# A change to a kernel

A Trainium2 kernel in raw Bass. Each change is traced through the code before it is run; then its result is given, and at the end why.

## The inputs

From the reference program:

~~~python
kernel_name = 'mk_perceiver_d2_seqx_r8_3d9806'
~~~

The reference program's inputs, by name, type and shape:

~~~text
x: float32 [32, 32, 128]
ctx_1024: float32 [32, 257, 128]
L0_attn_Wk: float32 [128, 128]
L0_attn_Wv: float32 [128, 128]
L0_attn_Wr: float32 [128, 128]
L0_attn_Wo: float32 [128, 128]
L0_attn_time_decay: float32 [128]
L0_attn_time_first: float32 [128]
L0_attn_time_mix_key: float32 [128]
L0_attn_time_mix_value: float32 [128]
L0_attn_time_mix_receptance: float32 [128]
L0_ffn_shared_up: float32 [512, 128]
L0_ffn_shared_gate: float32 [512, 128]
L0_ffn_shared_down: float32 [128, 512]
L0_ffn_routed_up: float32 [7, 512, 128]
L0_ffn_routed_gate: float32 [7, 512, 128]
L0_ffn_routed_down: float32 [7, 128, 512]
L0_ffn_router_w: float32 [7, 128]
L1_xattn_w1: float32 [128, 512]
L1_xattn_b1: float32 [512]
L1_xattn_w2: float32 [512, 128]
L1_xattn_b2: float32 [128]
L1_xattn_g1: float32 [128]
L1_xattn_beta1: float32 [128]
L1_xattn_g2: float32 [128]
L1_xattn_beta2: float32 [128]
L1_xattn_g3: float32 [128]
L1_xattn_beta3: float32 [128]
L1_attn_Wq: float32 [128, 128]
L1_attn_bq: float32 [128]
L1_attn_Wk: float32 [128, 128]
L1_attn_bk: float32 [128]
L1_attn_Wv: float32 [128, 128]
L1_attn_bv: float32 [128]
L1_attn_Wo: float32 [128, 128]
L1_attn_bo: float32 [128]
L1_attn_Whel: float32 [16, 64, 8]
L1_attn_bhel: float32 [16, 64]
L1_ffn_gate: float32 [128, 16]
L1_ffn_W1: float32 [16, 128, 256]
L1_ffn_b1: float32 [16, 256]
L1_ffn_W2: float32 [16, 256, 128]
L1_ffn_b2: float32 [16, 128]
~~~

## The kernel

This version passes the check below. Parts that the changes do not touch are left out, as marked.

~~~python
import math
from contextlib import ExitStack
import concourse.bass as bass
from concourse import mybir
F32 = mybir.dt.float32
F32R = mybir.dt.float32r
BF16 = mybir.dt.bfloat16
I32 = mybir.dt.int32
ALU = mybir.AluOpType
ACT = mybir.ActivationFunctionType
AX = mybir.AxisListType
P = 128
NSEQ, T, D = 32, 32, 128
NT = NSEQ * T // P
HT = NT // 2
# ... lines 16 to 18 left out
S = 257
EPS = 1e-5
# ... lines 21 to 30 left out
MATS = [("Wk", D), ("Wv", D), ("Wr", D), ("Wo", D), ("router", NE0 - 1), ("dw1", FFD), ("dw2", FFD),
        ("WqE", D), ("WkE", D), ("WvT", D), ("WoT", D), ("Whel", NH // 2 * 2 * P), ("WqD", 4 * P), ("WkD", 4 * P),
        ("gate", NE1)]
ROWS = [("g1", D), ("be1", D), ("g2", D), ("be2", D), ("g3", D), ("be3", D), ("b2", D), ("bv", D), ("bo", D)]
CONSTS = [("ident", P), ("causal", P), ("seq4", SPT), ("slot4", SPT * HD), ("biaslo", 1), ("maskA", 1), ("maskB", 1),
# ... lines 36 to 46 left out
def build(nc, d):
    with ExitStack() as ctx:
        def sb(name, shape, dt=F32):
            return ctx.enter_context(nc.sbuf_tensor(name, shape, dt))
        def sem(name):
            return ctx.enter_context(nc.semaphore(name))
        turn = [ctx.enter_context(nc.psum_tensor(f"turn{k}", [P, 512], F32)) for k in range(2)]
        pair = [ctx.enter_context(nc.psum_tensor(f"pair{k}", [P, 2, 512], F32)) for k in range(3)]
        bank = [turn[k][:, :] for k in range(2)] + [pair[k][:, j, :] for k in range(3) for j in range(2)]
# ... lines 56 to 64 left out
        X = sb("X", [P, NT, D])
        Y = sb("Y", [P, NT, D])
        Y2b = sb("Y2b", [P, NT * D + 8])
        Y2 = Y2b[:, 0:NT * D].rearrange("p (t h) -> p t h", t=NT)
        YT = sb("YT", [P, NT * P])
        st = sb("st", [P, NT, 6])
        mv = sb("mv", [P, NT, 2])
        ve, ry, rt = sb("ve", [P, NT]), sb("ry", [P, NT]), sb("rt", [P, NT])
# ... lines 73 to 100 left out
        def slot(k, n=1):
            return work[:, k * HN:(k + n) * HN]
        def vcol(name, k=0, n=1):
            return vec[:, VEC_AT[name][0] + k:VEC_AT[name][0] + k + n]
        def mcol(name, k=0, n=None):
            a, w = MAT_AT[name]
            return mat[:, a + k:a + k + (w if n is None else n)]
        def rcol(name):
            return row[:, ROW_AT[name][0]:ROW_AT[name][0] + D]
        def ccol(name):
            return con[:, CON_AT[name][0]:CON_AT[name][0] + CON_AT[name][1]]
        def half(buf, h):
            return buf[:, h * HT:(h + 1) * HT, :].rearrange("p t h -> p (t h)")
# ... lines 114 to 117 left out
        ident = ccol("ident")
        cprobs = lambda t: work[:, t * 260:t * 260 + S]
        cpT = lambda t: work[:, 2200 + t * 256:2200 + (t + 1) * 256]
        rmix = lambda h, g: slot(3 * h + g)
        rexp = lambda h, k: slot(6 + 4 * h + k)
        mo, tdt = slot(15), slot(16)
# ... lines 124 to 128 left out
        act_out = [slot(1), slot(2)]
        moe_copy = lambda h: slot(5 + h)
        g3f = arena_r[0:3 * NE1, 18 * HN:20 * HN]
        mb2_parts = [arena_r[0:3 * NE1, 20 * HN + k * D:20 * HN + (k + 1) * D] for k in range(2)]
        sprob, spT, smask = (lambda h: slot(11 + h)), (lambda h: slot(13 + h)), (lambda h: slot(15 + h))
        hid = lambda h: slot(4 * h, 4)
# ... lines 135 to 146 left out
        sq = lambda m: slot(4 + 2 * (m % 2), 2)
        n2 = lambda m: slot(8 + m % 2)
        sx, ex, ets = (lambda u: slot(10 + u % 2)), (lambda u: slot(12 + u % 2)), (lambda u: slot(14 + u % 2))
        oT = lambda h: slot(16)
        hsum, hm = (lambda u: hstat[:, 16 * (u % 2):16 * (u % 2) + 16]), hstat[:, 32:48]
        vb_at = [Y2b[:, 0:HN], wraw[:, 0:HN], arena[:, 30 * HN:31 * HN], arena[:, 31 * HN:32 * HN],
                 Y2b[:, HN:2 * HN], wraw[:, HN:2 * HN], wraw[:, 2 * HN:3 * HN], slot(17)]
# ... lines 154 to 158 left out
        HEL_HI = 11
        def whel(b, par):
            buf, b = (wh[0], b) if b < HEL_HI else (wl[0], b - HEL_HI)
            at = b * P + T * (1 - par)
            return buf[:, at:at + P]
        first_pair = arena[:, 26 * HN:28 * HN]
        def parts_of(w):
            return gpart[:, 0:NT * 3 * w].rearrange("p (t n) -> p t n", t=NT)
        x_loaded, con_loaded, par_loaded, zl_loaded = sem("x_loaded"), sem("con_loaded"), sem("par_loaded"), sem("zl_loaded")
        zT_loaded, z_loaded = ([sem(f"{n}_loaded{t}") for t in range(NT)] for n in ("zT", "z"))
        rw_loaded = sem("rw_loaded")
        z_turned, z_copied = sem("z_turned"), sem("z_copied")
        TURN_AT = [(2, 3), (6, 7)]
        dve_step, act_step, pool_step = sem("dve_step"), sem("act_step"), sem("pool_step")
        const_ready = sem("const_ready")
        eps_ready, n_var, n_inv = sem("eps_ready"), sem("n_var"), sem("n_inv")
        tok_ready = sem("tok_ready")
        tr_done = sem("tr_done")
        feat_ready = sem("feat_ready")
        y_hi, y_lo, y_lo2 = sem("y_hi"), sem("y_lo"), sem("y_lo2")
        c_scores, c_max, c_probs, c_key, c_ptr, c_pT, c_out, c_x = (
            sem("c_" + n) for n in ("scores", "max", "probs", "key", "ptr", "pT", "out", "x"))
        r_decay = sem("r_decay")
        r_omt, r_w, r_kvr, r_er, r_arg, r_relu, r_exp, r_rw, r_out = (
            sem("r_" + n) for n in ("omt", "w", "kvr", "er", "arg", "relu", "exp", "rw", "out"))
        m_logits, m_shift, m_exp, m_parts, m_gT, m_g3, m_gf, m_b2 = (
            sem("m_" + n) for n in ("logits", "shift", "exp", "parts", "gT", "g3", "gf", "b2"))
        LOGITS, MIXED_OUT = [bank[0], bank[6]], [bank[2], bank[6]]
# ... lines 187 to 192 stand in the diff
        h_s, h_sxa, h_sxd, h_sub, h_exp, h_sum, h_et, h_ets, h_pv, h_o, h_out, h_x = (
            sem("h_" + n) for n in ("s", "sxa", "sxd", "sub", "exp", "sum", "et", "ets", "pv", "o", "out", "x"))
        moe = [{n: sem(f"moe{k}_{n}") for n in (
            "wload", "whi", "wsplit", "gbc", "xcm", "xch", "xcp", "gate", "mm", "act", "mul", "hi", "prod", "down",
            "copied", "back", "x")} for k in range(2)]
        stored = sem("stored")
        NF0, NF1 = FF0 // P, FF1 // P
        STEPS0 = [(k, h, f) for k in range(2) for h in range(2) for f in range(NF0)]
        STEPS1 = [(k, h, f) for k in range(4) for h in range(2) for f in range(NF1)]
        GBC0, GATE0, UP0 = bank[0], bank[2], [bank[3], bank[4], bank[5], bank[1]]
        UP1 = bank[2:6]
        BACK = [bank[0], bank[3]]
        LAST0, LAST1 = ((len(s) - n - 1, len(s) - 1) for s, n in ((STEPS0, NF0), (STEPS1, NF1)))
        FREE0 = {"mul": 2, "prod": 4, "down": 2, "xcm": 2, "mm": 2 * NF0, "act": 1}
        FREE1 = {"mul": 2 * NF1, "prod": 4, "down": 4, "act": 4}
        SUMMED = [[len(s) * (n - 1) + at + 1 + free["down"] for at in last]
                  for s, n, last, free in ((STEPS0, NE0 // 2, LAST0, FREE0), (STEPS1, NE1 // 4, LAST1, FREE1))]
        WC = FF0
        WCH0, WCH1 = W0C // WC, W1C // WC
        ph4 = [b[:, 0:HN] for b in ph] + [b[:, W1C:W1C + HN] for b in wh]
        pl4 = [b[:, 0:HN] for b in pl] + [b[:, W1C:W1C + HN] for b in wl]
        def bodies(eng, n, body, peeled=0):
            for i in range(peeled):
# ... lines 216 to 223 left out
        def _(sp):
            xv = d["x"].rearrange("(t p) h -> p t h", p=P)
            sp.dma_start(X[:, :, :], xv).then_inc(x_loaded, 16)
# ... lines 227 to 253 left out
            for s in range(4):
                j, k = s // 2, s % 2
                for g in range(4):
                    pr = 2 * g + k
                    hd = 2 * pr + j
                    to = slice(64 * j + T, 64 * j + 2 * T)
# ... lines 260 to 278 left out
            for h in range(2):
                sp.wait_ge(moe[1]["x"], h + 1)
                sp.dma_start(ov[:, h * HT:(h + 1) * HT, :], X[:, h * HT:(h + 1) * HT, :]).then_inc(stored, 16)
            sp.wait_ge(stored, 32)
        @block.tensor
        def _(pe):
            turns = [0]
            def turn4(src):
                n = turns[0]
                turns[0] += 1
                pe.wait_ge(tok_ready, n + 1)
                if n >= 2:
                    pe.wait_ge(feat_ready, n - 1)
                for i in range(HT):
                    last = pe.transpose(blk(bank[n % 2], i), src(i), ident)
# ... lines 294 to 299 left out
            def cross(call, between=None):
# ... lines 301 to 312 left out
                def turn_probs(t):
# ... lines 314 to 318 left out
                    for c in range(2):
                        last = pe.transpose(blk(b, c), blk(cprobs(t), c), ident)
# ... lines 321 to 347 left out
            def logits(name, ne, call, tiles):
                for t in tiles:
                    last = pe.matmul(LOGITS[call][:, t * NE1:t * NE1 + ne], blk(YT, t), mcol(name), start=True, stop=True)
# ... lines 351 to 358 left out
            def turn_back(m, h):
                pe.wait_ge(m["copied"], h + 1)
                for i in range(HT):
                    last = pe.transpose(blk(BACK[h], i), blk(moe_copy(h), i), ident)
# ... lines 363 to 367 left out
            def moe0():
# ... lines 369 to 376 left out
                def gate(i, q):
                    k, h, f = STEPS0[q % len(STEPS0)]
                    pe.wait_ge(m["act"], len(STEPS0) * i + q + FREE0["act"])
                    a, cols = slice(f * P, (f + 1) * P), slice(h * HN, (h + 1) * HN)
                    mm3(GATE0, wh[k][:, a], wl[k][:, a], yTh[:, cols], yTl[:, cols], True, True)\
                        .then_inc(m["gate"], 1)
                def value(q, xh, xl):
                    k, h, f = STEPS0[q % len(STEPS0)]
                    b = slice(FF0 + f * P, FF0 + (f + 1) * P)
                    mm3(UP0[q % 4], wh[k][:, b], wl[k][:, b], xh, xl, True, True).then_inc(m["mm"], 1)
                def shared_value(q):
                    cols = slice(STEPS0[q][1] * HN, (STEPS0[q][1] + 1) * HN)
# ... lines 389 to 404 left out
                def down(i, q, whole):
# ... lines 406 to 408 left out
                    c = slice(2 * FF0 + f * P, 2 * FF0 + (f + 1) * P)
# ... lines 410 to 421 left out
                def first_values():
                    pe.sem_inc(m["mm"], FREE0["mm"])
                    pe.sem_inc(m["down"], FREE0["down"])
# ... lines 425 to 441 left out
            def moe1():
                m = moe[1]
                pe.sem_inc(m["down"], FREE1["down"])
# ... lines 445 to 451 left out
                def up(i, q):
                    k, h, f = STEPS1[q % len(STEPS1)]
                    base = len(STEPS1) * i
                    cols = slice(h * HN, (h + 1) * HN)
# ... lines 456 to 458 left out
                    a = slice((k % 2) * 2 * FF1 + f * P, (k % 2) * 2 * FF1 + (f + 1) * P)
                    mm3(UP1[q % 4], wh[1 - k // 2][:, a], wl[1 - k // 2][:, a], yTh[:, cols], yTl[:, cols], True, True)\
                        .then_inc(m["mm"], 1)
                def down(i, q, whole):
                    k, h, f = STEPS1[q]
                    pe.wait_ge(m["prod"], len(STEPS1) * i + q + 1 + FREE1["prod"])
                    c = slice((k % 2) * 2 * FF1 + FF1 + f * P, (k % 2) * 2 * FF1 + FF1 + (f + 1) * P)
# ... lines 466 to 495 left out
            def turn_rows(t):
                pe.wait_ge(zT_loaded[t], 16)
                for k in range(2):
                    for i in range(4):
                        b, c = SPT * t + 2 * k + i // 2, i % 2
                        last = pe.transpose(blk(bank[TURN_AT[t][k]], i), zT[:, b, c * P:(c + 1) * P], ident)
# ... lines 502 to 506 left out
            for h in range(2):
                n = turn4(lambda i: Y[:, h * HT + i, :])
# ... lines 509 to 517 left out
            n = turn4(lambda i: Y[:, i, :])
# ... lines 519 to 521 left out
            n = turn4(lambda i: Y[:, HT + i, :])
# ... lines 523 to 532 left out
            for h in range(2):
                if h == 1:
                    idle(7, 7)
                pe.wait_ge(r_rw, h + 1)
                for i in range(HT):
                    last = pe.matmul(blk(MIXED_OUT[h], i), blk(rw(h), i), mcol("Wo"), start=True, stop=True)
                last.then_inc(r_out, 1)
                if h == 1:
                    first_values()
                idle((19, 8)[h], 7)
                n = turn4(lambda i: Y[:, h * HT + i, :])
                idle(2, 7)
                pe.wait_ge(feat_ready, n)
                logits("router", NE0 - 1, 0, range(h * HT, (h + 1) * HT))
            first_gates()
            turn_gates(3 * NE0, 0)
            main()
            for h in range(2):
                idle((7, 5)[h], 5)
                n = turn4(lambda i: Y[:, h * HT + i, :])
                idle(2, 5)
                pe.wait_ge(feat_ready, n)
                for i in range(HT):
                    y = blk(yt(h), i)
# ... lines 557 to 562 stand in the diff
                pe.wait_ge(feat_ready, n)
                for i in range(HT):
                    last = pe.matmul(blk(bank[6 + h], i), blk(spT(h), i), Y[:, h * HT + i, :], start=True, stop=True)
                last.then_inc(a_out, 1)
            def turn_half(h):
                return turn4(lambda i: Y2[:, h * HT + i, :])
            def other_turns(t):
                if t == 2:
                    pe.wait_ge(feat_ready, turn_half(1))
                if t == NT:
                    idle(16, 2)
                    turn_half(0)
            idle(18, 5)
            n = turn_half(0)
            idle(2, 5)
            pe.wait_ge(feat_ready, n)
            cross(1, other_turns)
            for h in range(2):
                if h == 1:
                    turn_half(1)
                pe.wait_ge(feat_ready, 13 + h)
                for f in range(FFD // P):
                    u = h * (FFD // P) + f
# ... lines 586 to 589 left out
                    pe.matmul(bank[2 + u % 2], blk(mcol("dw1"), f), yt(h), start=True, stop=True).then_inc(f_h, 1)
                pe.wait_ge(f_relu, (h + 1) * (FFD // P))
                pe.wait_ge(c_pT, 2 * NT)
                for i in range(HT):
                    for f in range(FFD // P):
                        last = pe.matmul(blk(bank[4 + h], i), blk(hid(h), f * HT + i), blk(mcol("dw2"), f),
                                         start=f == 0, stop=f == FFD // P - 1)
                last.then_inc(f_out, 1)
            def dots(u, w):
                h, g = HEL[u]
                cols = slice(h * HN, (h + 1) * HN)
# ... lines 601 to 629 left out
            def score(u, p):
# ... lines 631 to 639 left out
                for i in range(2):
                    cols = slice((2 * p + i) * P, (2 * p + i + 1) * P)
                    for k in range(2):
                        for j in range(2):
                            o = pair[2][:, j, (2 * i + k) * P:(2 * i + k + 1) * P]
                            rows = slice(64 * j, 64 * j + 64)
                            pe.matmul(o, rot(4 * u + k)[rows, cols], rot(4 * u + 2 + k)[rows, cols],
                                      start=True, stop=False, skip_group_check=True)
                        for j in range(2):
                            o = pair[2][:, j, (2 * i + k) * P:(2 * i + k + 1) * P]
                            rows = slice(64 * j, 64 * j + 64)
# ... lines 651 to 653 left out
            def turn_weights(u):
# ... lines 655 to 660 left out
                for i in range(HT):
                    last = pe.transpose(blk(bank[0], i), blk(ex(u), i), ident)
# ... lines 663 to 675 left out
            def values(t, b):
                by_slot = mcol("WvT").rearrange("p (g s x) -> p s g x", g=4, s=4)
# ... lines 678 to 683 left out
            def turn_results(h):
                if h == 0:
                    pe.wait_ge(h_ets, 5)
                turn4(lambda i: Y[:, h * HT + i, :])
            def project_out(h):
# ... lines 689 to 691 left out
                for i in range(HT):
                    last = pe.matmul(blk(bank[1], i), blk(oT(h), i), mcol("WoT"), start=True, stop=True)
                last.then_inc(h_out, 1)
            n = turn4(lambda i: Y[:, i, :])
# ... lines 696 to 704 left out
            for u in range(len(HEL) + 2):
# ... lines 706 to 721 left out
                if u == 1:
                    pe.wait_ge(h_dk, 3)
                    turn4(lambda i: Y[:, HT + i, :])
# ... lines 725 to 735 left out
            for h in range(2):
# ... lines 737 to 739 left out
                n = turn4(lambda i: Y[:, h * HT + i, :])
# ... lines 741 to 745 left out
        def _(act):
            count = {"turn": 0, "step": 0, "norm": 0}
            def step(ins):
                count["step"] += 1
                ins.then_inc(act_step, 1)
                act.wait_ge(act_step, count["step"])
            def copy_turned(dst):
# ... lines 753 to 755 left out
                act.activation(dst, bank[n % 2], ACT.Copy).then_inc(feat_ready, 1)
            def inverse_std(*halves):
                hs = slice(halves[0] * HT, (halves[-1] + 1) * HT)
                count["norm"] += 1
                act.wait_ge(n_var, count["norm"])
                step(act.activation(ry[:, hs], mv[:, hs, 1], ACT.Ln, bias=eps[:, :]))
                act.activation(ry[:, hs], ry[:, hs], ACT.Exp, scale=-0.5).then_inc(n_inv, 1)
            def round_turned(h):
                act.wait_ge(feat_ready, count["turn"])
                c = slice(h * HN, (h + 1) * HN)
                act.activation(yTh[:, c], YT[:, c], ACT.Copy).then_inc(y_hi, 1)
            def weights_hi(m, load, k, c, free):
# ... lines 768 to 770 left out
                cols = slice(c * WC, (c + 1) * WC)
                act.activation(wh[k][:, cols], wraw[:, cols], ACT.Copy).then_inc(m["whi"], 1)
# ... lines 773 to 777 left out
            def copy_rows(t):
                for k in range(2):
                    act.wait_ge(z_turned, 2 * t + k + 1)
                    act.activation(rows_of(t, k), bank[TURN_AT[t][k]], ACT.Copy).then_inc(z_copied, 1)
# ... lines 782 to 795 left out
            for g, (w, mix) in enumerate((("Wk", "tmk"), ("Wv", "tmv"), ("Wr", "tmr"))):
                act.activation(mix_w(0, g), mcol(w), ACT.Copy, scale=vcol(mix)).then_inc(r_w, 1)
                act.activation(mix_w(1, g), mcol(w), ACT.Copy, scale=omt[:, g:g + 1]).then_inc(r_w, 1)
# ... lines 799 to 822 left out
            def copy_sum(m, h):
                act.wait_ge(m["down"], SUMMED[m is moe[1]][h])
                act.activation(moe_copy(h), bank[6 + h], ACT.Copy).then_inc(m["copied"], 1)
            def body0(i, last):
# ... lines 827 to 834 left out
                for q in range(len(STEPS0)):
# ... lines 836 to 841 left out
                    if f == 1 and not (last and un == 3) and not (peeled and un == 0):
                        act.wait_ge(m["xcm"], 4 * i + un + FREE0["xcm"])
                        act.wait_ge(m["mm"], NF0 * (4 * i + un) + FREE0["mm"])
                        act.activation(xch[(un + 1) % 2][:, :], GBC0, ACT.Copy).then_inc(m["xch"], 1)
                    c = q % (2 * NF0) - 2
                    if 0 <= c < WCH0 and not (last and k == 1):
                        weights_hi(m, 2 * i + k + 1, (k + 1) % 2, c, 2 * NF0 * (2 * i + k) + FREE0["down"])
                    act.wait_ge(m["mul"], base + q + 1 + FREE0["mul"])
                    act.wait_ge(m["down"], base + q + FREE0["down"] - 1)
                    if last and q == len(STEPS0) - 1:
                        act.preload_act_table_set(LN_EXP)
                    act.activation(ph[q % 2][:, :], UP0[q % 4], ACT.Copy).then_inc(m["hi"], 1)
                    if last and q == len(STEPS0) - NF0:
                        copy_sum(m, 0)
            m = moe[0]
            act.sem_inc(m["act"], FREE0["act"])
            act.preload_act_table(ACT.Silu)
            bodies(act, NE0 // 2, body0, 1)
            copy_sum(m, 1)
            for h in range(2):
                inverse_std(h)
                copy_turned(yt(h))
            for h in range(2):
                act.wait_ge(a_masked, h + 1)
                for i in range(HT):
                    t = h * HT + i
                    last = act.activation(blk(sprob(h), i), blk(smask(h), i), ACT.Exp, bias=nmx[:, t:t + 1],
                                          scale=scale, accum_out=ssum[:, t:t + 1])
# ... lines 870 to 875 stand in the diff
            inverse_std(1)
            for t in range(NT):
                act.wait_ge(c_max, t + 1)
                act.activation(cprobs(t), bank[2 + t % 2][:, 0:S], ACT.Exp, bias=nmx[:, t:t + 1], scale=scale,
                               accum_out=ssum[:, t:t + 1]).then_inc(c_probs, 1)
                if t == 2:
                    copy_turned(yt(1))
            inverse_std(0)
            for h in range(2):
                copy_turned(yt(h))
                act.wait_ge(c_key, 2 * NT)
                for f in range(FFD // P):
                    u = h * (FFD // P) + f
                    act.wait_ge(f_h, u + 1)
                    act.activation(hid(h)[:, f * HN:(f + 1) * HN], bank[2 + u % 2], ACT.Relu,
                                   bias=vcol("db1", f)).then_inc(f_relu, 1)
                    if f == 0:
                        inverse_std(1 - h)
            def squares(m):
                if m >= 2:
                    act.wait_ge(h_n2, m - 1)
                for j in range(2):
                    n = 2 * m + j
# ... lines 899 to 904 left out
            def extract(u, p):
# ... lines 906 to 908 left out
                for j in (2, 3):
                    rows = slice(T * j, T * j + T)
                    last = act.activation(own_scores(u, p, rows), own_banks(rows), ACT.Copy)
# ... lines 912 to 933 left out
            for u in range(len(HEL) + 2):
# ... lines 935 to 949 left out
                if u >= 2:
# ... lines 951 to 953 left out
                    act.activation(ets(u - 2), bank[0], ACT.Copy).then_inc(h_ets, 1)
# ... lines 955 to 971 left out
            act.sem_inc(m["act"], FREE1["act"])
# ... lines 973 to 987 left out
            def body1(i, last):
                m, base = moe[1], len(STEPS1) * i
                for q in range(len(STEPS1)):
                    act.wait_ge(m["mul"], base + q + 1 + FREE1["mul"])
                    act.wait_ge(m["down"], base + q - 3 + FREE1["down"])
                    act.activation(ph4[q % 4], UP1[q % 4], ACT.Copy).then_inc(m["hi"], 1)
# ... lines 994 to 997 left out
            for h in range(2):
                act.wait_ge(m_g3, 3 + h)
                c = slice(h * HN, (h + 1) * HN)
                act.activation(g3f[:, c], g3b[0:3 * NE1, c], ACT.Copy).then_inc(m_gf, 1)
# ... lines 1002 to 1005 left out
        def _(pool):
# ... lines 1007 to 1009 left out
            pool.memset(eps[:, :], EPS).then_inc(eps_ready, 1)
            pool.memset(ck[:, :], LN2 * 10)
            pool.memset(hc[:, :], 0.0)
            pool.memset(mcol("Whel"), 0.0).then_inc(h_zero, 1)
            pool.wait_ge(con_loaded, 16)
            pool.tensor_copy(identb[:, :], ident)
# ... lines 1016 to 1022 left out
            pool.tensor_tensor(omt[:, :], omt[:, :], vcol("tmk", 0, 3), ALU.subtract).then_inc(r_omt, 1)
            pool.wait_ge(par_loaded, 4 * 16)
            pool.sem_inc(const_ready, 1)
            def y_rest(h, n):
                pool.wait_ge(y_hi, n)
                c = slice(h * HN, (h + 1) * HN)
                pool.tensor_tensor(yTl[:, c], YT[:, c], yTh[:, c].bitcast(F32), ALU.subtract).then_inc(y_lo, 1)
            def weights_lo(m, nch, load, k):
                for c in range(nch):
                    cols = slice(c * WC, (c + 1) * WC)
                    pool.wait_ge(m["whi"], nch * load + c + 1)
                    pool.tensor_tensor(wl[k][:, cols], wraw[:, cols], wh[k][:, cols].bitcast(F32), ALU.subtract)\
# ... lines 1035 to 1043 left out
            pool.wait_ge(tok_ready, 8)
# ... lines 1045 to 1051 left out
            pool.tensor_scalar(hc[:, 0:8], hc[:, 0:8], m_bias, None, ALU.add).then_inc(pool_step, 1)
            pool.wait_ge(strips_loaded, 64 * 16)
            whole = HEL_HI * P + T
            parts = [(wh[0][:, 0:whole], mcol("Whel", 0, whole)), (wl[0][:, 0:5 * P], mcol("Whel", HEL_HI * P, 5 * P))]
            for w, raw in parts:
                pool.tensor_scalar(w, raw, m_third, None, ALU.mult).then_inc(pool_step, 1)
            pool.wait_ge(pool_step, 4)
            pool.tensor_scalar(hc[:, 8:16], hc[:, 0:8], m_second, None, ALU.mult)
            pool.tensor_scalar(hc[:, 24:28], hc[:, 4:8], m_even, None, ALU.mult)
            strips = [(xch[0][:, :], xcl[0][:, :], mcol("WqD")), (xch[1][:, :], xcl[1][:, :], mcol("WkD"))]
# ... lines 1062 to 1064 left out
            for w, raw in parts:
                pool.tensor_tensor(w, raw, w.bitcast(F32), ALU.subtract)
            for hi, lo, w in strips:
                last = pool.tensor_tensor(lo, w, hi.bitcast(F32), ALU.subtract)
            last.then_inc(h_w, 1)
            def stack_q(u):
                pool.wait_ge(h_dq, u + 1)
                s = two_rows(stack(u, 0))
                pool.tensor_tensor(s, by_parity(dot_q(u)), s.bitcast(F32), ALU.subtract).then_inc(h_qs, 1)
            def add_squares(m):
# ... lines 1075 to 1078 left out
                pool.tensor_tensor(n2(m).rearrange("p (j m) -> p j m", j=2), s4[:, :, 0], s4[:, :, 1], ALU.add)\
                    .then_inc(h_n2, 1)
            def pair_hi(src, k, c):
                cols = slice(c * WC, (c + 1) * WC)
                own_wait(pool)
                pool.tensor_copy(wh[1 - k][:, cols], src[:, cols]).then_inc(moe[1]["whi"], 1)
            def pair_lo(src, load, k, c):
                cols = slice(c * WC, (c + 1) * WC)
                pool.wait_ge(moe[1]["whi"], WCH1 * load + c + 1)
                pool.tensor_tensor(wl[1 - k][:, cols], src[:, cols], wh[1 - k][:, cols].bitcast(F32), ALU.subtract)\
# ... lines 1089 to 1092 left out
            pool.tensor_tensor(mb2_parts[1], mb2[:, :], mb2_parts[0].bitcast(F32), ALU.subtract).then_inc(m_b2, 1)
# ... lines 1094 to 1121 left out
        def _(dve):
            count = {"step": 0, "norm": 0}
            def step(ins):
                count["step"] += 1
                ins.then_inc(dve_step, 1)
                dve.wait_ge(dve_step, count["step"])
            def statistics(halves, src):
                ts = range(halves[0] * HT, (halves[-1] + 1) * HT)
                for t in ts:
                    last = dve.bn_stats(st[:, t, :], src[:, t, :])
                step(last)
                for t in ts:
                    last = dve.bn_aggr(mv[:, t, :], st[:, t, :])
                count["norm"] += 1
                last.then_inc(n_var, 1)
                return count["norm"]
            def layernorm(halves, src, dst, after=None):
                normal(halves, src, dst, statistics(halves, src), after)
            def normal(halves, src, dst, n, after=None):
                hs = slice(halves[0] * HT, (halves[-1] + 1) * HT)
                dve.wait_ge(n_var, n)
                v, r, w = ve[:, hs], ry[:, hs], rt[:, hs]
                step(dve.tensor_scalar(v, mv[:, hs, 1], EPS, None, ALU.add))
                dve.wait_ge(n_inv, n)
                step(dve.tensor_tensor(w, r, r, ALU.mult))
                step(dve.scalar_tensor_tensor(w, w, -0.5, v, ALU.mult, ALU.mult))
                step(dve.scalar_tensor_tensor(r, w, 1.5, r, ALU.add, ALU.mult))
                for h in halves:
                    for t in range(h * HT, (h + 1) * HT):
                        last = dve.tensor_scalar(dst[:, t, :], src[:, t, :], mv[:, t, 0:1], ry[:, t:t + 1],
                                                 ALU.subtract, ALU.mult)
                    if after is None:
                        last.then_inc(tok_ready, 1)
# ... lines 1155 to 1166 stand in the diff
                    step(dve.tensor_reduce(nmx[:, t:t + 1], bank[2 + t % 2][:, 0:S], AX.X, ALU.max))
                    dve.tensor_scalar(nmx[:, t:t + 1], nmx[:, t:t + 1], -float(D) ** -0.5, None, ALU.mult)\
                        .then_inc(c_max, 1)
                def last_key(t):
                    v, weight = (X, Y2)[call][:, t, :], cprobs(t)[:, S - 1:S]
                    if call == 1:
                        step(dve.reciprocal(ssum[:, t:t + 1], ssum[:, t:t + 1]))
                        step(dve.tensor_tensor(pkey[:, t:t + 1], weight, ssum[:, t:t + 1], ALU.mult))
                        weight = pkey[:, t:t + 1]
                    dve.scalar_tensor_tensor(v, zkey[:, t, :], weight, v, ALU.mult, ALU.add).then_inc(c_key, 1)
                def result(t):
                    dve.wait_ge(c_key, NT * call + t + 1)
                    dve.wait_ge(c_out, NT * call + t + 1)
                    o = bank[6 + t % 2]
                    if call == 0:
                        dve.tensor_tensor(X[:, t, :], o[:, 0:D], X[:, t, :], ALU.add).then_inc(c_x, 1)
                    else:
                        dve.scalar_tensor_tensor(Y2[:, t, :], o[:, 0:D], ssum[:, t:t + 1], Y2[:, t, :],
                                                 ALU.mult, ALU.add).then_inc(c_x, 1)
                if call == 1:
                    top(0)
                    top(1)
                for t in range(NT + 2):
# ... lines 1190 to 1203 left out
            def second_rest(n):
                dve.wait_ge(y_hi, n)
                dve.tensor_tensor(yTl[:, HN:2 * HN], yt(1), yTh[:, HN:2 * HN].bitcast(F32), ALU.subtract).then_inc(y_lo2, 1)
            def over_experts(v, ne):
                return v[:, :].rearrange("p (t a) -> p t a", a=1).to_broadcast([P, NT, ne])
            def shifted_logits(ne, r0, call):
                dve.wait_ge(m_logits, 2 * call + 2)
                lg = LOGITS[call][:, 0:NT * NE1].rearrange("p (t e) -> p t e", e=NE1)[:, :, 0:ne]
                step(dve.tensor_reduce(gs1[:, :], lg, AX.X, ALU.max))
                dve.tensor_tensor(gq[:, :, r0:r0 + ne], lg, over_experts(gs1, ne), ALU.subtract).then_inc(m_shift, 1)
                dve.wait_ge(m_shift, call + 1)
            def keep_top(k, ne, r0, rev, call):
                pv, qv, rv = (b[:, :, r0:r0 + ne] for b in (gp, gq, gr))
                order = ccol(rev).rearrange("p (a e) -> p a e", a=1).to_broadcast([P, NT, ne])
                for j in range(k):
                    if j == 0:
                        step(dve.scalar_tensor_tensor(rv, qv, 0.0, order, ALU.is_equal, ALU.mult))
                    else:
                        step(dve.tensor_reduce(gs1[:, :], qv, AX.X, ALU.max))
                        step(dve.tensor_tensor(rv, qv, over_experts(gs1, ne), ALU.is_equal))
                        step(dve.tensor_tensor(rv, rv, order, ALU.mult))
                    if j == 1 and call == 0:
                        step(dve.tensor_reduce(gs2[:, :], pv, AX.X, ALU.add))
                    step(dve.tensor_reduce(gs1[:, :], rv, AX.X, ALU.max))
# ... lines 1228 to 1230 left out
                    step(dve.scalar_tensor_tensor(qv, rv, NEG, qv, ALU.mult, ALU.add))
                step(dve.scalar_tensor_tensor(pv, qv, 0.5 * NEG, pv, ALU.is_lt, ALU.mult))
                step(dve.tensor_reduce(gs1[:, :], pv, AX.X, ALU.add))
            def routing_parts(w, call, meanwhile=None):
# ... lines 1235 to 1237 left out
                step(dve.tensor_tensor(r, g, p3[0], ALU.subtract))
                step(dve.tensor_copy(p3[1], r))
                step(dve.tensor_tensor(r, r, p3[1], ALU.subtract))
# ... lines 1241 to 1243 left out
                for h in range(2):
                    dve.wait_ge(m_gT, 2 * call + h + 1)
                    src = GATES_T[call][h][0:3 * w, 0:HN]
                    c = slice(h * HN, (h + 1) * HN)
                    dve.tensor_copy(g3b[0:3 * w, c], src).then_inc(m_g3, 1)
            def add_experts(m, h):
                dve.wait_ge(m["back"], h + 1)
                dve.tensor_tensor(half(X, h), BACK[h], half(X, h), ALU.add).then_inc(m["x"], 1)
            dve.wait_ge(x_loaded, 16)
            layernorm((0, 1), X, Y)
            in_strip = ident.rearrange("p (s x) -> p s x", x=T)
            dve.wait_ge(h_zero, 1)
            dve.wait_ge(con_loaded, 16)
            for m, v in ((m_even, in_strip[:, 0:4:2, 0:8]), (m_odd, in_strip[:, 1:4:2, 0:8]), (m_second, in_strip[:, :, 8:16]),
                         (m_third, in_strip[:, :, 16:24]), (m_bias, in_strip[:, :, 24:T]), (m_rest, in_strip[:, :, 25:26])):
                dve.tensor_reduce(m, v, AX.XY, ALU.add).then_inc(h_mask, 1)
            dve.wait_ge(h_mask, 6)
            dve.tensor_tensor(m_third, m_third, m_rest, ALU.add).then_inc(h_mask, 1)
            dve.wait_ge(zl_loaded, 16 * SPT)
            var = [0, 0]
            def first_half(t):
                if t == 5:
                    dve.wait_ge(c_x, HT)
                    var[0] = statistics((0,), X)
                if t == NT:
                    normal((0,), X, Y, var[0])
            cross(0, first_half)
            var[1] = statistics((1,), X)
# ... lines 1272 to 1275 left out
            step(dve.tensor_scalar(tdn[:, :], tdn[:, :], -1.0, None, ALU.mult))
            newseq = ccol("newseq").rearrange("p (a t) -> p a t", a=1).to_broadcast([P, SPH, T])
            step(dve.tensor_tensor(step_bias[:, 0:1], tdn[:, :], vcol("tf"), ALU.add))
            dve.tensor_scalar(step_bias[:, 1:2], step_bias[:, 0:1], -1.0, None, ALU.mult)
            step(dve.tensor_scalar(tdt.rearrange("p (b t) -> p b t", t=T), newseq, tdn[:, :], None, ALU.add))
            normal((1,), X, Y, var[1])
            mx, num, den = (r[:, 1:HN + 1] for r in run)
            mxp, nump, denp = (r[:, 0:HN] for r in run)
            for h in range(2):
                K, past, kept = bank[2 + 3 * h], rexp(h, 0), rexp(h, 2)
                dve.wait_ge(r_kvr, 2 * h + 1)
                step(dve.tensor_tensor_scan(mx, tdt, K, NEG, ALU.add, ALU.max))
                step(dve.scalar_tensor_tensor(past, mxp, vcol("tf"), K, ALU.subtract, ALU.subtract))
# ... lines 1289 to 1291 left out
            def out_projected(h):
                dve.wait_ge(r_out, h + 1)
                step(dve.tensor_tensor(half(X, h), MIXED_OUT[h], half(X, h), ALU.add))
                var[h] = statistics((h,), X)
            for h in range(2):
# ... lines 1297 to 1300 left out
                step(dve.tensor_tensor(kv, E2S, V, ALU.mult))
                dve.tensor_tensor_scan(num, E1S, kv, 0.0, ALU.mult, ALU.add)
                dve.tensor_tensor_scan(den, E1S, E2S, 0.0, ALU.mult, ALU.add)
# ... lines 1304 to 1306 left out
                step(dve.tensor_tensor(top, E, V, ALU.mult))
                dve.tensor_tensor(later(top), later(nump), later(top), ALU.add)
                step(dve.tensor_tensor(later(E), later(denp), later(E), ALU.add))
                if h == 1:
                    normal((0,), X, Y, var[0])
                dve.wait_ge(r_er, h + 1)
                step(dve.scalar_tensor_tensor(mo, rmix(h, 2), 1.0, E, ALU.add, ALU.mult))
                step(dve.reciprocal(mo, mo))
                dve.tensor_tensor(rw(h), top, mo, ALU.mult).then_inc(r_rw, 1)
            out_projected(1)
            normal((1,), X, Y, var[1])
            dve.wait_ge(const_ready, 1)
            m = moe[0]
            dve.sem_inc(m["mul"], FREE0["mul"])
            dve.sem_inc(m["prod"], FREE0["prod"])
            dve.sem_inc(m["xcm"], FREE0["xcm"])
# ... lines 1323 to 1325 left out
            step(dve.scalar_tensor_tensor(gs1[:, :], gs2[:, :], 1e-9, gs1[:, :], ALU.mult, ALU.add))
            step(dve.reciprocal(gs1[:, :], gs1[:, :]))
            step(dve.tensor_tensor(gp[:, :, 1:NE0], gp[:, :, 1:NE0], over_experts(gs1, NE0 - 1), ALU.mult))
            def scale_input(un, g):
                dve.wait_ge(m["gbc"], g + 1)
                dve.tensor_tensor(GBC0, GBC0, yt(un % 2), ALU.mult).then_inc(m["xcm"], 1)
            def input_lo(un, g):
                dve.wait_ge(m["xch"], g + 1)
                dve.tensor_tensor(xcl[un % 2][:, :], GBC0, xch[un % 2][:, :].bitcast(F32), ALU.subtract)\
                    .then_inc(m["xcp"], 1)
            def gated(i, q):
# ... lines 1337 to 1340 left out
                dve.tensor_tensor(up, act_out[q % 2], up, ALU.mult).then_inc(m["mul"], 1)
# ... lines 1342 to 1352 left out
            def body0(i, last):
                for q in range(len(STEPS0)):
# ... lines 1355 to 1357 left out
                    dve.tensor_tensor(pl[q % 2][:, :], UP0[q % 4], ph[q % 2][:, :].bitcast(F32), ALU.subtract)\
# ... lines 1359 to 1364 left out
            for h in range(2):
                add_experts(m, h)
                dve.wait_ge(m["x"], h + 1)
                normal((h,), X, Y, statistics((h,), X))
            for h in range(2):
                hs = slice(h * HT, (h + 1) * HT)
                s3 = smask(h).rearrange("p (t k) -> p t k", t=HT)
                causal = ccol("causal").rearrange("p (a k) -> p a k", a=1).to_broadcast([P, HT, P])
                dve.wait_ge(a_scores, h + 1)
                step(dve.tensor_tensor(s3, bank[2 + h].rearrange("p (t k) -> p t k", t=HT), causal, ALU.add))
                step(dve.tensor_reduce(nmx[:, hs], s3, AX.X, ALU.max))
                dve.tensor_scalar(nmx[:, hs], nmx[:, hs], -float(D) ** -0.5, None, ALU.mult).then_inc(a_masked, 1)
            for h in range(2):
                hs = slice(h * HT, (h + 1) * HT)
                dve.wait_ge(tok_ready, 9 + h)
                step(dve.reciprocal(ssum[:, hs], ssum[:, hs]))
            def attended(h):
                dve.wait_ge(a_out, h + 1)
                for i in range(HT):
                    t = h * HT + i
                    last = dve.scalar_tensor_tensor(Y2[:, t, :], blk(bank[6 + h], i), ssum[:, t:t + 1], Y[:, t, :],
                                                    ALU.mult, ALU.add)
                last.then_inc(a_y2, 1)
# ... lines 1388 to 1396 stand in the diff
                if t == 0:
                    norm1(1, var[1])
                if t == 6:
                    dve.wait_ge(c_x, NT + HT)
                    norm2(0, statistics((0,), Y2))
            cross(1, other_norms)
            norm2(1, statistics((1,), Y2))
            def decoder_sum(h):
                dve.wait_ge(tok_ready, 13 + h)
# ... lines 1406 to 1418 stand in the diff
            var[1] = decoder_end(1, var[1])
            def keys(u):
                dve.wait_ge(h_hk, u + 1)
                if u >= 3:
                    dve.wait_ge(h_s, 2 * u - 4)
                dve.tensor_scalar(dot_k(u, 1), bank[1], k_bias(u % 4), m_odd, ALU.add, ALU.mult)
                s = two_rows(stack(u, 1))
                dve.scalar_tensor_tensor(s, by_parity(bank[1]), k_bias(u % 4), s.bitcast(F32), ALU.add, ALU.subtract)\
                    .then_inc(h_dk, 1)
            def extract(u, p):
                dve.wait_ge(h_s, 2 * u + p + 1)
                if u >= 2:
                    dve.wait_ge(h_exp, u - 1)
                for j in (0, 1):
                    rows = slice(T * j, T * j + T)
                    last = dve.tensor_copy(own_scores(u, p, rows), own_banks(rows))
                last.then_inc(h_sxd, 1)
            def normalise(m):
                dve.wait_ge(h_inv, m + 1)
                if m >= 4:
                    dve.wait_ge(h_s, 2 * (m // 2) - 2)
                for j in range(2):
                    n = 2 * m + j
                    inv = n2(m)[:, j * 256:(j + 1) * 256].rearrange("p (b s) -> p b s", s=T // 2)
                    for c in range(2):
                        out = rot(n).rearrange("p (b c s) -> p c b s", c=2, s=T // 2)[:, c]
                        src = bank[2 + n % 4][:, c * 256:(c + 1) * 256].rearrange("p (b s) -> p b s", s=T // 2)
                        last = dve.scalar_tensor_tensor(out, inv, (QF, 1.0)[m % 2] * 1e12, src, ALU.min, ALU.mult)
                    last.then_inc(h_norm, 1)
            def value_blocks(t, b):
                dve.wait_ge(h_v, HT if t < HT else t + 1)
                keep = ccol("slot4").rearrange("p (a s x) -> p a s x", a=1, s=4).to_broadcast([P, 4, 4, HD])
                for j in range(SPT):
                    v = b[:, 32 * j:32 * j + 32].rearrange("p (g a x) -> p g a x", g=4, a=1).to_broadcast([P, 4, 4, HD])
                    last = dve.tensor_tensor(vb(t).rearrange("p (g b s x) -> p b g s x", g=4, b=4, s=4)[:, j], v, keep,
                                             ALU.mult)
                last.then_inc(h_vb, 1)
            def softmax_shift(u):
                dve.wait_ge(h_sxd, 2 * u + 2)
                dve.wait_ge(h_sxa, 2 * u + 2)
                s3 = sx(u).rearrange("p (g t) -> p g t", t=T)
                step(dve.tensor_reduce(hm, s3, AX.X, ALU.max))
                top = hm.rearrange("p (g a) -> p g a", a=1).to_broadcast([P, NH, T])
                dve.tensor_tensor(s3, s3, top, ALU.subtract).then_inc(h_sub, 1)
            def softmax_sum(u):
                dve.wait_ge(h_exp, u + 1)
                r = hsum(u)
                step(dve.tensor_reduce(r, ex(u).rearrange("p (g t) -> p g t", t=T), AX.X, ALU.add))
                dve.reciprocal(r, r).then_inc(h_sum, 1)
            def result(u):
                h, g = HEL[u]
                dve.wait_ge(h_pv, u + 1)
                dve.wait_ge(h_sum, u + 1)
                for j in range(SPT):
                    rows = slice(T * j, T * j + T)
                    inv = hsum(u)[rows, :].rearrange("p (i s a) -> p i s a", i=4, a=1).to_broadcast([T, HT, 4, HD])
                    src = bank[1][rows, :].rearrange("p (i b s x) -> p b i s x", i=4, b=4, s=4)[:, j]
                    out = Y[rows, h * HT:(h + 1) * HT, g * 32:(g + 1) * 32].rearrange("p i (s x) -> p i s x", s=4)
                    last = dve.tensor_tensor(out, src, inv, ALU.mult)
# ... lines 1478 to 1487 stand in the diff
            dve.wait_ge(h_w, 1)
            keys(0)
            for t in range(HT):
                value_blocks(t, blk(bank[6], t))
            for u in range(len(HEL) + 2):
                if 1 <= u <= len(HEL):
                    extract(u - 1, 0)
                if u >= 2:
                    softmax_sum(u - 2)
                if u + 1 < len(HEL):
                    keys(u + 1)
                if u == 7:
                    add_out(0)
                if 1 <= u <= len(HEL):
                    extract(u - 1, 1)
                if 2 <= u <= 5:
# ... lines 1504 to 1509 stand in the diff
                if 1 <= u <= len(HEL):
                    softmax_shift(u - 1)
                if u == 0:
# ... lines 1513 to 1518 stand in the diff
            dve.sem_inc(m["mul"], FREE1["mul"])
            dve.sem_inc(m["prod"], FREE1["prod"])
            dve.wait_ge(h_x, 2)
            layernorm((1,), X, Y)
            second_rest(6)
            shifted_logits(NE1, 0, 1)
            keep_top(TOP1, NE1, 0, "rev1", 1)
            step(dve.tensor_scalar(gs1[:, :], gs1[:, :], 1e-12, None, ALU.max))
            step(dve.reciprocal(gs1[:, :], gs1[:, :]))
            step(dve.tensor_tensor(gp[:, :, :], gp[:, :, :], over_experts(gs1, NE1), ALU.mult))
            routing_parts(NE1, 1)
            def weigh(i, q):
                base = len(STEPS1) * i
                k, h, f = STEPS1[q % len(STEPS1)]
                dve.wait_ge(m["act"], base + q + 1 + FREE1["act"])
                if f == 0:
                    dve.wait_ge(m["gbc"], 8 * i + q // NF1 + 1)
                dve.tensor_tensor(UP1[q % 4], act_out[q % 2], bank[h], ALU.mult).then_inc(m["mul"], 1)
            def body1(i, last):
                for q in range(len(STEPS1)):
                    if not last or q + 1 < len(STEPS1):
                        weigh(i, q + 1)
                    dve.wait_ge(m["hi"], len(STEPS1) * i + q + 1)
                    dve.tensor_tensor(pl4[q % 4], UP1[q % 4], ph4[q % 4].bitcast(F32), ALU.subtract)\
# ... lines 1543 to 1547 left out
def kernel(**inputs):
# ... lines 1549 to 1589 left out
    mats = {"Wk": a["L0_attn_Wk"], "Wv": a["L0_attn_Wv"], "Wr": a["L0_attn_Wr"], "Wo": a["L0_attn_Wo"],
            "router": a["L0_ffn_router_w"].T, "dw1": a["L1_xattn_w1"], "dw2": chunks(a["L1_xattn_w2"]),
            "WqE": a["L1_attn_Wq"].T, "WkE": a["L1_attn_Wk"].T, "WvT": a["L1_attn_Wv"][slot_feats].T,
            "WoT": a["L1_attn_Wo"].T[slot_feats], "Whel": whel, "WqD": strips(a["L1_attn_Wq"]),
            "WkD": strips(a["L1_attn_Wk"]), "gate": a["L1_ffn_gate"]}
    rows = {"g1": a["L1_xattn_g1"], "be1": a["L1_xattn_beta1"], "g2": a["L1_xattn_g2"], "be2": a["L1_xattn_beta2"],
            "g3": a["L1_xattn_g3"], "be3": a["L1_xattn_beta3"], "b2": a["L1_xattn_b2"],
            "bv": a["L1_attn_bv"][slot_feats], "bo": a["L1_attn_bo"]}
# ... lines 1598 to 1605 left out
    consts = {"ident": np.eye(P), "causal": np.where(same & (tok[None, :] <= tok[:, None]), 0, NEG),
# ... lines 1607 to 1641 left out
~~~

## The check

Each version is built for the chip and then run in the instruction-level simulator with its race detector on. The run must end, and the outputs must be finite and agree with the reference within bounds. A version can fail by a data race, a semaphore race, a deadlock, NaN or inf, wrong values, a read of memory that it has not written, or a refusal by the build. The simulator fills memory that was never written with NaN and refuses most reads of bytes that still belong to an earlier tile. The race detector takes semaphore waits and drains, with what follows from them, as order. Queue order serves between TensorE's matmuls and transposes, except in the row-tile case below; on another engine it does not order a compute instruction's write after an earlier compute instruction's read, whatever the distance. It also counts as data races, when nothing orders them, two engines on one PSUM bank and 32-partition quadrant, reads included; two matmuls from different row tiles of one tiling mode into one bank and quadrant; and two Pool instructions in which different Q7 cores both read or both write the same 16 partitions, the cores being counted from each operand's start partition. A wait on an engine's compute instruction covers its earlier compute instructions. Most reads of SBUF or PSUM bytes last written under another tensor's name are refused, padding included.

## Change 1, to the kernel above

~~~diff
--- before.py
+++ after.py
@@ -187,6 +187,7 @@
         GATES_T = [[b.bitcast(BF16) for b in two] for two in (bank[6:8], bank[0:2])]
         a_scores, a_masked, a_out, a_y2 = (sem("a_" + n) for n in ("scores", "masked", "out", "y2"))
         f_h, f_relu, f_out, f_sum = (sem("f_" + n) for n in ("h", "relu", "out", "sum"))
+        h_bvt, h_bvc, h_bvo, h_bvx = (sem("h_" + n) for n in ("bvt", "bvc", "bvo", "bvx"))
         h_w, h_zero, h_mask, strips_loaded, qk_loaded = (sem(n) for n in ("h_w", "h_zero", "h_mask", "strips_loaded", "qk_loaded"))
         h_hel, h_sq, h_n2, h_inv, h_norm, h_d, h_dq, h_hk, h_qs, h_dk, h_v, h_vb = (
             sem("h_" + n) for n in ("hel", "sq", "n2", "inv", "norm", "d", "dq", "hk", "qs", "dk", "v", "vb"))
@@ -557,6 +558,11 @@
                     last = pe.matmul(blk(bank[2 + h], i), y, y, start=True, stop=True)
                 last.then_inc(a_scores, 1)
             for h in range(2):
+                if h == 0:
+                    pe.transpose(bank[4][:, 0:P], rcol("bv"), ident).then_inc(h_bvt, 1)
+                else:
+                    pe.wait_ge(h_bvc, 1)
+                    pe.matmul(bank[4][:, P:2 * P], slot(9)[:, 0:P], mcol("WoT"), start=True, stop=True).then_inc(h_bvo, 1)
                 idle((3, 8)[h], 5)
                 n = turn4(lambda i: blk(sprob(h), i))
                 idle(2, 5)
@@ -870,6 +876,8 @@
                 last.then_inc(tok_ready, 1)
                 if h == 0:
                     copy_turned(spT(0))
+                    act.wait_ge(h_bvt, 1)
+                    act.activation(slot(9)[:, 0:P], bank[4][:, 0:P], ACT.Copy).then_inc(h_bvc, 1)
             copy_turned(spT(1))
             inverse_std(0)
             copy_turned(yt(0))
@@ -1155,12 +1163,24 @@
                     else:
                         step(last)
                         after(h)
+            def normal_affine(h, buf, n, g, dst, shift):
+                ts = range(h * HT, (h + 1) * HT)
+                hs = slice(h * HT, (h + 1) * HT)
+                dve.wait_ge(n_var, n)
+                v, r, w = ve[:, hs], ry[:, hs], rt[:, hs]
+                dve.tensor_scalar(v, mv[:, hs, 1], EPS, None, ALU.add)
+                for t in ts:
+                    last = dve.scalar_tensor_tensor(buf[:, t, :], buf[:, t, :], mv[:, t, 0:1], rcol(g), ALU.subtract, ALU.mult)
+                step(last)
+                dve.wait_ge(n_inv, n)
+                step(dve.tensor_tensor(w, r, r, ALU.mult))
+                step(dve.scalar_tensor_tensor(w, w, -0.5, v, ALU.mult, ALU.mult))
+                step(dve.scalar_tensor_tensor(r, w, 1.5, r, ALU.add, ALU.mult))
+                for t in ts:
+                    last = dve.scalar_tensor_tensor(dst[:, t, :], buf[:, t, :], ry[:, t:t + 1], shift(t), ALU.mult, ALU.add)
+                return last
             def along(name):
                 return rcol(name).rearrange("p (a h) -> p a h", a=1).to_broadcast([P, HT, D])
-            def affine(h, buf, g, b):
-                v = buf[:, h * HT:(h + 1) * HT, :]
-                step(dve.tensor_tensor(v, v, along(g), ALU.mult))
-                return dve.tensor_tensor(v, v, along(b), ALU.add)
             def cross(call, between=None):
                 def top(t):
                     dve.wait_ge(c_scores, NT * call + t + 1)
@@ -1388,9 +1408,9 @@
                 dve.wait_ge(a_y2, h + 1)
                 return statistics((h,), Y2)
             def norm1(h, n):
-                normal((h,), Y2, Y2, n, lambda h: affine(h, Y2, "g1", "be1").then_inc(tok_ready, 1))
+                normal_affine(h, Y2, n, "g1", Y2, lambda t: rcol("be1")).then_inc(tok_ready, 1)
             def norm2(h, n):
-                normal((h,), Y2, Y2, n, lambda h: affine(h, Y2, "g2", "be2").then_inc(tok_ready, 1))
+                normal_affine(h, Y2, n, "g2", Y2, lambda t: rcol("be2")).then_inc(tok_ready, 1)
             norm1(0, attended(0))
             var[1] = attended(1)
             def other_norms(t):
@@ -1406,13 +1426,17 @@
                 dve.wait_ge(tr_done, 13 + h)
                 v = Y2[:, h * HT:(h + 1) * HT, :]
                 step(dve.tensor_tensor(v, v, along("b2"), ALU.add))
+                xv = X[:, h * HT:(h + 1) * HT, :]
+                dve.tensor_tensor(xv, xv, along("be3"), ALU.add)
+                if h == 0:
+                    dve.wait_ge(h_bvo, 1)
+                    dve.tensor_tensor(rcol("bo"), bank[4][:, P:2 * P], rcol("bo"), ALU.add).then_inc(h_bvx, 1)
                 dve.wait_ge(f_out, h + 1)
                 dve.tensor_tensor(half(Y2, h), bank[4 + h], half(Y2, h), ALU.add).then_inc(f_sum, 1)
                 dve.wait_ge(f_sum, h + 1)
                 return statistics((h,), Y2)
             def decoder_end(h, n):
-                normal((h,), Y2, Y2, n, lambda h: step(affine(h, Y2, "g3", "be3")))
-                step(dve.tensor_tensor(half(X, h), half(Y2, h), half(X, h), ALU.add))
+                step(normal_affine(h, Y2, n, "g3", X, lambda t: X[:, t, :]))
                 return statistics((h,), X)
             normal((0,), X, Y, decoder_end(0, decoder_sum(0)))
             var[1] = decoder_sum(1)
@@ -1478,10 +1502,10 @@
                 last.then_inc(h_o, 1)
                 if g == 3:
                     dve.wait_ge(h_o, u + 1)
-                    v = Y[:, h * HT:(h + 1) * HT, :]
-                    dve.tensor_tensor(v, v, along("bv"), ALU.add).then_inc(tok_ready, 1)
-                    xv = X[:, h * HT:(h + 1) * HT, :]
-                    step(dve.tensor_tensor(xv, xv, along("bo"), ALU.add))
+                    dve.sem_inc(tok_ready, 1)
+            def add_bias(h):
+                xv = X[:, h * HT:(h + 1) * HT, :]
+                step(dve.tensor_tensor(xv, xv, along("bo"), ALU.add))
             def add_out(h):
                 dve.wait_ge(h_out, h + 1)
                 dve.tensor_tensor(half(X, h), bank[1], half(X, h), ALU.add).then_inc(h_x, 1)
@@ -1504,6 +1528,7 @@
                     value_blocks(HT + u - 2, blk(bank[0], u - 2))
                 if u == 9:
                     var[0] = statistics((0,), X)
+                    add_bias(1)
                 if u < len(HEL):
                     normalise(2 * u)
                     normalise(2 * u + 1)
@@ -1513,6 +1538,8 @@
                     normal((1,), X, Y, var[1])
                 if u >= 2:
                     result(u - 2)
+                if u == 6:
+                    add_bias(0)
             normal((0,), X, Y, var[0])
             add_out(1)
             m = moe[1]
~~~

### Trace

1. Hunks in order.
 - Semaphores `h_bvt, h_bvc, h_bvo, h_bvx` are created.
 - PE, self-attention: a transpose of `rcol("bv")` into `bank[4][:, 0:P]`, and at h=1 a matmul of `slot(9)[:, 0:P]` with `WoT` into `bank[4][:, P:2 * P]`.
 - ACT: copies `bank[4][:, 0:P]` to `slot(9)[:, 0:P]` after `copy_turned(spT(0))`.
 - DVE: `normal_affine` replaces `affine`. It touches ve, ry, rt, mv, buf and dst.
 - `norm1`/`norm2` call `normal_affine`.
 - `decoder_sum`: adds be3 to X, and at h=0 reads `bank[4][:, P:2 * P]` into `rcol("bo")`. `decoder_end` writes X directly.
 - Helmet `result`: the bv addition becomes `dve.sem_inc(tok_ready, 1)`, and the bo addition moves to `add_bias`.
 - `add_bias(1)` runs at u=9 and `add_bias(0)` at u=6.

2. Arithmetic of the folded bias. The transpose gives out[x, p] = bv[x] when each partition holds the same row. The matmul computes lhsT.T @ rhs, so each row p becomes the sum over x of bv[x] * WoT[x, d]. That is bv carried through the output projection, and adding it to bo matches (Y + bv) @ WoT + bo. The shapes are [128,128] with 128 output columns, inside one bank. The operands are fp32 in SBUF and the output is in PSUM, which is legal.

3. Does the transpose at h=0 hit a `bank[4]` still in use? The earlier user is `UP0[1]`. Its last readers are ACT (`ph`) and DVE (`pl`), both before `add_experts` and `normal`. PE reaches this point after `turn4` waited on tok_ready increments that DVE issues after those reads. The ACT reads are ordered through `m["hi"]`, which DVE's unseen wait presumably takes, and `copy_sum` on ACT follows them and leads to `m["back"]`. This closes.

4. The hand-off through `slot(9)`: ACT waits `h_bvt` 1, copies, and increments `h_bvc`. PE waits `h_bvc` 1 and issues the matmul. Each semaphore has one increment and one wait. PE's first transpose writes columns 0:128 and the matmul writes 128:256. ACT's read is finished by `h_bvc`, so there is no bank conflict here. Slot 9 begins at column 4608. `cprobs` ends below 2080 and `cpT` at 2200 + 8*256 = 4248, and self-attention uses slots 11 to 16. No collision is visible. No cycle either: ACT needs `copy_turned(spT(0))`, whose turn PE issues at h=0, before the wait at h=1.

5. `normal_affine`: `ve` is written, then four `scalar_tensor_tensor` calls form (x - mean) * g, and `step(last)` waits for completion, which covers the `ve` write as well. Then come the three refinement steps, each stepped, and the final op forms buf * ry + shift. All operands are in SBUF, and the ops are legal. The result equals ((x-mean)*r)*g + b. The final increments are tok_ready in norm1/norm2, one per call, as before. In `decoder_end`, dst and the shift are both `X[:, t, :]`, elementwise in place, with be3 already added. That add to X is covered by the `f_sum` wait. This is sound.

6. What happens to `bank[4]` between the matmul and its read in `decoder_sum(0)`? DVE order is norm1(0), attended(1), `cross(1, other_norms)`, norm2(1), then `decoder_sum(0)`. In `cross`, scores use `bank[2 + t % 2]`, results use `bank[6 + t % 2]`, and turns use banks 0 and 1. The bank `b` of `turn_probs` is left out. But PE waits `c_pT` 2*NT just before writing `bank[4 + h]`, which suggests that the turned probabilities sit in banks 4 and 5. Then `blk(b, 1)` would be columns 128:256, exactly the saved product, and it would be overwritten before DVE reads it, giving wrong values. The deciding line is unseen, so this remains likely rather than proven.

7. Who writes `bank[4]` after the read? PE's feed-forward at h=0 prints
 `last = pe.matmul(blk(bank[4 + h], i), blk(hid(h), f * HT + i), blk(mcol("dw2"), f), ...)`
 which covers all 512 columns of bank 4, 128:256 included. Before it PE waits `feat_ready` 13, `f_relu` (FFD/P) and `c_pT` 2*NT. DVE's read is
 `dve.tensor_tensor(rcol("bo"), bank[4][:, P:2 * P], rcol("bo"), ALU.add).then_inc(h_bvx, 1)`.
 Does any PE wait depend on it? `h_bvx` is new, and the diff adds no wait on it anywhere; unchanged hidden lines cannot name it.

8. Could an indirect chain order it? `f_relu` comes from ACT. For h=0 ACT does `copy_turned(yt(0))`, waits `c_key` 2*NT and `f_h`, and after f=0 runs `inverse_std(1)`. That inverse waits the n_var of `statistics((1,), Y2)`, which DVE issues before norm2(1), hence before the new read. Outside DVE, the n_var produced by `decoder_sum(0)` is awaited only by `inverse_std(0)` in ACT's h=1 trip. `f_sum` 1 is itself behind `f_out` 1. `c_pT` and `c_key` belong to cross. So no DVE event at or after the read reaches PE before the h=0 `dw2` matmul. DVE's read waits `tr_done` 13 and `h_bvo` 1 only, both long before that matmul.

9. So the read and PE's write share a bank, all four quadrants and bytes, and neither is ordered before the other. The Trainium skill's PSUM page says that TensorE writing while VectorE reads one bank and quadrant is a collision with no arbitration, so semaphores must guard it by bank. DVE's `f_out` wait stands after the read and orders only the following `half(Y2, h)` addition.

10. Helmet tail: `dve.wait_ge(h_o, u + 1)` precedes the `sem_inc` of tok_ready, so Y is complete. `add_bias(0)` at u=6 precedes `add_out(0)` at u=7 and the statistics at u=9. `add_bias(1)` at u=9 precedes `add_out(1)` after the loop. The X half 1 reads of `normal((1,), X, Y, var[1])` at u=0 are covered by many later steps. `rcol("bo")` was written long before. Nothing else fails.

11. Weighing: the missing wait between the `bank[4]` read and the `dw2` matmul is present on every schedule and is met in mid-run. The probable overwrite in `cross(1)` would show only in the final comparison. The forecast is a data race on PSUM bank 4 between VectorE and TensorE, with wrong values as the second candidate.

Verdict before the run: it fails with a data race (chance of passing: 4 in 100).

### Result

The version failed with a data race.

~~~text
PsumBankConflict: PSUM bank conflict (core 0): DVE READ(pair1) and the earlier PE WRITE(pair1) both use PSUM bank 4, partitions 0-31, and nothing orders them: the earlier instruction is PE instruction #1067 and engine DVE is only synchronized with PE instructions through #1059.
Prior Instruction I-1479 :  PE Matmult out=[dt.float32@pair1_set+128:[[1024, 128], [1, 128]]] in=[dt.float32@mat_set+1031:[[5143, 128], [1, 128]], dt.float32@work_set+128:[[9224, 128], [1, 128]]] start_tensor_calc=True stop_tensor_calc=False tile_size=(128, 128) tile_position=(0, 0) 
Current Instruction I-5485 : DVE TensorTensor wait:S[h_bvo]>=1 out=[dt.float32@row_set+1024:[[1152, 128], [1, 128]]] in=[dt.float32@pair1_set+128:[[1024, 128], [1, 128]], dt.float32@row_set+1024:[[1152, 128], [1, 128]]] op=AluOpType.add  update:S[h_bvx]++1
~~~

## Trying a fix

Steps 7 to 9 found it: PE #1067 (I-1479, `pair1_set+128`, `work_set+128`) is the h=0, f=0, i=1 `dw2` matmul; I-5485 is the bo read. Step 6's likely `cross(1)` overwrite needs the read and PE's wait on `h_bvx` earlier, before `cross(1)`.

~~~diff
--- before.py
+++ after.py
@@ -583,4 +583,5 @@
             idle(2, 5)
             pe.wait_ge(feat_ready, n)
+            pe.wait_ge(h_bvx, 1)
             cross(1, other_turns)
             for h in range(2):
@@ -1414,4 +1415,6 @@
             norm1(0, attended(0))
             var[1] = attended(1)
+            dve.wait_ge(h_bvo, 1)
+            dve.tensor_tensor(rcol("bo"), bank[4][:, P:2 * P], rcol("bo"), ALU.add).then_inc(h_bvx, 1)
             def other_norms(t):
                 if t == 0:
@@ -1429,7 +1432,4 @@
                 xv = X[:, h * HT:(h + 1) * HT, :]
                 dve.tensor_tensor(xv, xv, along("be3"), ALU.add)
-                if h == 0:
-                    dve.wait_ge(h_bvo, 1)
-                    dve.tensor_tensor(rcol("bo"), bank[4][:, P:2 * P], rcol("bo"), ALU.add).then_inc(h_bvx, 1)
                 dve.wait_ge(f_out, h + 1)
                 dve.tensor_tensor(half(Y2, h), bank[4 + h], half(Y2, h), ALU.add).then_inc(f_sum, 1)
~~~

The bo read now needs only `h_bvo`, which PE raises before `a_out` 2, so no cycle arises. PE's wait on `h_bvx` orders every later bank 4 write, in `cross(1)` and `dw2`, after the read. `norm1(0)` already reads another part of the row tensor, so its load should be covered. The remaining risk is a second fault in the folded affine or helmet lines, hidden so far; it looks small. Chance of passing: 88 in 100.

The patched version passed the check.

The pass confirms the moved read and its order before the `dw2` write; the patched version was not run on a chip. Step 6's overwrite still rests on left-out lines. "needs ... PE's wait on `h_bvx`" is false: the moved read precedes DVE's `c_max`, which ACT awaits before `c_probs` and its later `f_relu`. PE awaits that `f_relu` before `dw2`; its wait for the probabilities that it turns is left out. With the read moved, the added wait gives the order again, but it also makes the first scores of `cross(1)` wait for `attended(1)`, which they do not need.

## Why change 1 failed

The rule is the PSUM page's: two engines on one bank and quadrant must be ordered by semaphore. Before the change these lines needed no such order, because the biases came from SBUF rows and no product was parked in `bank[4]`. The fault is real on a chip: that page describes `PSUM_COLLISION` with wrong data, and a write that lands early replaces the saved product even without overlap.

The trace in hindsight. The forecast was right, by the real cause. Steps 7 to 9 decided it, naming the `dw2` matmul, the read and the missing order.

Step 8 says the DVE waits were "both long before that matmul". The message puts DVE's knowledge of PE at #1059, only 8 instructions before #1067. The latest printed edge is not `tr_done` 13 but `n_inv`: ACT waits `f_h` 1 before the `inverse_std(1)` that `norm2(1)` awaits, so DVE knows of the `dw1` matmul with f=0. Step 8 left this edge out; it still does not reach the `dw2` matmul.

Step 7 asks who writes "after the read"; in the run the write was the earlier access.

Step 3's unseen wait ("presumably") was not needed: PE's `turn_back`, whose call is left out, awaits `copied`, which ACT's last `copy_sum` raises after those reads. Step 6 rested on the left-out bank of `turn_probs`. The runs do not settle step 6's overwrite in `cross(1)`. The patched version reads before `cross(1)` and makes PE wait for that read, so it lacks this fault whichever bank the turned probabilities use.

To carry over. When a change parks a result in a PSUM bank for a later read, list every later writer of its quadrants of that bank, and every other engine that uses them, and find, for each, what orders it after the read; a wait placed after the read on the reader's own engine does not hold the writer back.
